# A change to a kernel

A Trainium2 kernel in raw Bass. Each change is traced through the code before it is run; then its result is given, and at the end why.

## The inputs

From the reference program:

~~~python
kernel_name = 'mk_xattn_seq_d4_seqx_r4_f4b385'
~~~

The reference program's inputs, by name, type and shape:

~~~text
x: float32 [8, 112, 256]
ctx_768: float32 [8, 375, 192]
mask_BxS_bf0: bool [8, 112]
mask_BxS2_bf0: bool [8, 375]
L0_xattn_Wq1: float32 [256, 1024]
L0_xattn_Wk1: float32 [256, 1024]
L0_xattn_Wv1: float32 [256, 1024]
L0_xattn_Wo1: float32 [1024, 256]
L0_xattn_bo1: float32 [256]
L0_xattn_Wq2: float32 [256, 1024]
L0_xattn_Wk2: float32 [192, 1024]
L0_xattn_Wv2: float32 [192, 1024]
L0_xattn_Wo2: float32 [1024, 256]
L0_xattn_bo2: float32 [256]
L0_xattn_Wp: float32 [256, 2048]
L0_xattn_bp: float32 [2048]
L0_xattn_Wf: float32 [1024, 256]
L0_xattn_bf: float32 [256]
L0_xattn_g1: float32 [256]
L0_xattn_b1: float32 [256]
L0_xattn_g2: float32 [256]
L0_xattn_b2: float32 [256]
L0_xattn_g3: float32 [256]
L0_xattn_b3: float32 [256]
L1_xattn_wq1: float32 [256, 1024]
L1_xattn_wk1: float32 [256, 1024]
L1_xattn_wv1: float32 [256, 1024]
L1_xattn_wo1: float32 [1024, 256]
L1_xattn_bo1: float32 [256]
L1_xattn_wq2: float32 [256, 1024]
L1_xattn_wk2: float32 [192, 1024]
L1_xattn_wv2: float32 [192, 1024]
L1_xattn_wo2: float32 [1024, 256]
L1_xattn_bo2: float32 [256]
L1_xattn_w_ff1: float32 [256, 2048]
L1_xattn_b_ff1: float32 [2048]
L1_xattn_w_ff2: float32 [1024, 256]
L1_xattn_b_ff2: float32 [256]
L1_xattn_ln1_g: float32 [256]
L1_xattn_ln1_b: float32 [256]
L1_xattn_ln2_g: float32 [256]
L1_xattn_ln2_b: float32 [256]
L1_xattn_ln3_g: float32 [256]
L1_xattn_ln3_b: float32 [256]
L2_xattn_Wq: float32 [256, 1024]
L2_xattn_Wk: float32 [192, 1024]
L2_xattn_Wv: float32 [192, 1024]
L2_xattn_Wo: float32 [1024, 256]
L2_xattn_bo: float32 [256]
L2_xattn_gamma: float32 [256]
L2_xattn_beta: float32 [256]
L3_xattn_ln1_w: float32 [256]
L3_xattn_ln1_b: float32 [256]
L3_xattn_qkv_w: float32 [256, 768]
L3_xattn_qkv_b: float32 [768]
L3_xattn_proj_w: float32 [256, 256]
L3_xattn_proj_b: float32 [256]
L3_xattn_ln2_w: float32 [256]
L3_xattn_ln2_b: float32 [256]
L3_xattn_q_w: float32 [256, 256]
L3_xattn_q_b: float32 [256]
L3_xattn_k_w: float32 [192, 256]
L3_xattn_k_b: float32 [256]
L3_xattn_v_w: float32 [192, 256]
L3_xattn_v_b: float32 [256]
L3_xattn_out_w: float32 [256, 256]
L3_xattn_out_b: float32 [256]
L3_xattn_ln3_w: float32 [256]
L3_xattn_ln3_b: float32 [256]
L3_xattn_mlp1_w: float32 [256, 1024]
L3_xattn_mlp1_b: float32 [1024]
L3_xattn_mlp2_w: float32 [1024, 256]
L3_xattn_mlp2_b: float32 [256]
~~~

## The kernel

This version passes the check below. Parts that the changes do not touch are left out, as marked.

~~~python
from collections import namedtuple
from contextlib import ExitStack
import numpy as np
import concourse.bass as bass
from concourse import mybir
B, T, C = 8, 112, 256
S2, E = 375, 192
SP = S2 + 1
KM = S2 // 3
H = 16
PAIR = 2 * T
NPAIR = B // 2
CHUNK = 4 * T
EPS = 1e-5
MASKED = -1e38
LAG_T, LAG_A = 2, 3
WO_AFTER, LNH_AFTER, LNT_AFTER = 1.1, 2.5, 3.1
NP_, WQ = 4, 512
Stage = namedtuple("Stage", "i self_ small ln res q k v o items loop_items end_items qscale escale nscale")
def make_stages():
    W = 1024
    L0s = dict(i=0, self_=True, small=False, ln=0, res=0, q=(0, 0, W), k=(1, 0, W), v=(2, 0, W), o=(3, 0, C),
# ... lines 23 to 36 left out
FF = namedtuple("FF", "value gate out ln res bias act early late")
FFS = {
    1: FF(2, 3, 0, 2, 2, 0, "erf", ((11, 4), (12, 5), (13, 1)), (14, 2)),
    3: FF(1, 2, 4, 5, 5, 16, "tanh", ((22, 0), (23, 3), (24, 5)), (25, 1)),
    6: FF(None, 5, 1, 9, 9, 32, "erf", (), None),
}
FIRST_ITEMS = ((0, 0), (1, 1), (2, 2), (3, 3))
N_LN = 10
Ev = namedtuple("Ev", "kind st a b par batch n seg prev", defaults=(None,) * 7)
def affine(c0, c1=0):
    return (c0, c1)
def at(c, p, plus=0):
    return c[0] + plus + c[1] * p if c[1] else c[0] + plus
DONE_KINDS = {"q": "q_lo", "k": "k_lo", "v": "v_ready", "wo": "x_ready", "ff2": "x_ready", "lnt": "hT_ready",
              "ffg": "gelu_ready", "ffa": "hid_ready"}
class Shape:
    def __init__(self, st):
        self.G = 4 if st.self_ else 1
        self.NU = H // self.G
        self.HPT = 4 if st.small else 2
        self.NT = H // self.HPT
        self.M = 32 if st.small else 64
        self.keys = T if st.self_ else S2
        self.KT = 1 if st.self_ else 3
        self.krows = T if st.self_ else KM
        self.VH = H * self.M // 512
        self.NV = self.VH * self.KT
        self.NO = 1 if st.small else 2
def build_schedule():
    stages = make_stages()
    shapes = [Shape(s) for s in stages]
    base = {"u": [0], "k": [0], "q": [0], "v": [0], "a": [0], "m": [0]}
    for s, sh in zip(stages, shapes):
# ... lines 70 to 74 left out
        base["m"].append(base["m"][-1] + (B if s.small else 0))
    def kv_pieces(st, tb, tp, with_k, with_q):
        sh = shapes[st.i]
        qs = [Ev("q", st, a=t, batch=tp) for t in range(sh.NT)] if with_q else []
        ks = [Ev("k", st, a=t, batch=tp if st.self_ else tb) for t in range(sh.NT)] if with_k else []
        vs = [Ev("v", st, a=hf, b=m, batch=tb) for hf in range(sh.VH) for m in range(sh.KT)]
        return qs, ks, vs
    def pair_events(st, last):
        sh = shapes[st.i]
        out = []
        def put(time, kind, **kw):
            out.append((time, Ev(kind, st, **kw)))
        for par in range(2):
            t0 = par * sh.NU
            me, nxt, nxt_pair = affine(par, 2), affine(par + 1, 2), affine(1, 1)
            for u in range(sh.NU):
                put(t0 + u, "scores", a=u, par=par, batch=me)
                put(t0 + u + 1, "norm", a=u, par=par, batch=me)
                put(t0 + u + LAG_T + .4, "trans", a=u, par=par, batch=me)
                put(t0 + u + LAG_A + .8, "av", a=u, par=par, batch=me)
                per = sh.NU // sh.NO
                if u % per == per - 1:
                    put(t0 + u + LAG_A + .85, "ao", a=u // per, par=par, batch=me)
            end = t0 + sh.NU - 1 + LAG_A
            put(end + 1 + WO_AFTER, "wo", a=st.res, b=st.res < N_LN - 1, par=par, batch=me)
            put(end + 1 + LNH_AFTER, "lnh", a=st.res + 1, par=par, batch=me)
            put(end + 1 + LNT_AFTER, "lnt", a=st.res + 1, par=par, batch=me)
            if st.i == 0:
                put(t0 + 1.5, "ctx", par=par, batch=me)
            if not (last and par == 1):
                put(t0 + (LAG_A - 2 if st.self_ else LAG_A + 3), "src", par=par, batch=nxt)
                if st.small:
                    put(t0 + sh.NU / 2, "mask", par=par + 1, batch=nxt)
                if st.self_:
                    for hf in range(sh.VH):
                        put(t0 + LAG_A + .2 + .4 * hf, "v", a=hf, b=0, par=par, batch=nxt)
                else:
                    for t in range(sh.NT):
                        ready = (t + 1) * sh.HPT - 1 + .2
                        at_ = max(ready, LAG_A + 4.2 + t) if sh.NT == 8 else ready
                        put(t0 + at_, "k", a=t, par=par, batch=nxt)
                    for m in range(sh.KT):
                        if st.small:
                            put(t0 + 8.6 + 2 * m, "v", a=0, b=m, par=par, batch=nxt)
                        else:
                            put(t0 + LAG_A + 9.6 + 1.5 * m, "v", a=0, b=m, par=par, batch=nxt)
                            put(end + .9 + m, "v", a=1, b=m, par=par, batch=nxt)
            if par == 1 and not last:
                for t in range(sh.NT):
                    if not st.self_:
                        put(t0 + (t + 1) * sh.HPT - 1 + .6, "q", a=t, par=par, batch=nxt_pair)
                    else:
                        step = 1 if st.small else .75
                        put(t0 + .2 + step * t, "q", a=t, par=par, batch=nxt_pair)
                        put(t0 + .55 + step * t, "k", a=t, par=par, batch=nxt_pair)
        for n, (i, slot) in enumerate(st.loop_items):
            put(sh.NU / 4 + n * sh.NU / 2, "w", a=i, b=slot, par=0, batch=affine(0, 1))
        if last:
            n = len(st.end_items) * 4
            for m, (i, slot) in enumerate((i, c) for i in st.end_items for c in range(4)):
                put(LAG_A + 1 + m * (2 * sh.NU - LAG_A - 2) / n, "w", a=i[0], b=i[1], par=0, batch=affine(slot))
        return out
    segments = []
    def prologue(st):
        qs, ks, vs = kv_pieces(st, affine(0), affine(0), True, True)
        zero = [Ev("zero", st, batch=affine(0))] if st.small and st.self_ else []
        mask = [Ev("mask", st, par=0, batch=affine(0))] if st.small else []
        return zero + mask + [e for pair in zip(qs, ks) for e in pair] + vs
    def in_turn(events, t0=0.0, step=1.0):
        return [(t0 + step * i, e) for i, e in enumerate(events)]
    segs = []
    first = [Ev("w", stages[0], a=i, b=s, batch=affine(c)) for i, s in FIRST_ITEMS[:2] for c in range(4)]
    for b in range(B):
        first.append(Ev("ln0", stages[0], a=0, par=b % 2, batch=affine(b)))
        first.append(Ev("lnh", stages[0], a=0, par=b % 2, batch=affine(b)))
        first.append(Ev("lnt", stages[0], a=0, par=b % 2, batch=affine(b)))
        if b == 1:
            first += [Ev("w", stages[0], a=i, b=s, batch=affine(c)) for i, s in FIRST_ITEMS[2:] for c in range(4)]
    first.append(Ev("src", stages[0], batch=affine(0)))
    first += prologue(stages[0])
    segs.append((0, 1, in_turn(first)))
    for st in stages:
        L = 2 * shapes[st.i].NU
        normal = pair_events(st, False)
        now = [(t, e) for t, e in normal if t < L]
        left = [(t - L, e._replace(par=e.par - 2, batch=(e.batch[0] - e.batch[1], e.batch[1]))) for t, e in normal if t >= L]
        segs.append((0, 1, now))
        segs.append((1, 3, now + left))
        final = pair_events(st, True) + left
        direct = st.i not in FFS and st.i + 1 < len(stages)
        follow = prologue(stages[st.i + 1]) if direct and st.self_ else []
        if follow:
            final += [(L - .5, Ev("src", follow[0].st, batch=affine(0)))]
            kv = [e for e in follow if e.kind != "v"]
            final += in_turn(kv, L + .2, .4) + in_turn([e for e in follow if e.kind == "v"], L + LAG_A + 2.2, .4)
        segs.append((3, 4, final))
        ev = []
        if st.res + 2 < N_LN:
            ev.append(Ev("bo", st, a=st.res + 2, par=0, batch=affine(0)))
        if st.i in FFS:
            ff = FFS[st.i]
            for c in range(2):
                for t in range(8):
                    ev.append(Ev("ffg", st, a=t, b=c))
                    if ff.value is not None:
                        ev.append(Ev("ffa", st, a=t, b=c))
                    if c == 0 and ff.early and t < 6:
                        ev += [Ev("w", st, a=i, b=s, batch=affine(q))
                               for i, s in ff.early[t // 2:t // 2 + 1] for q in (2 * (t % 2), 2 * (t % 2) + 1)]
                for j in range(4):
                    b = 4 * c + j
                    ev.append(Ev("ff2", st, a=ff.res, b=j, par=b % 2, batch=affine(b)))
                    if ff.res < N_LN - 1 and j:
                        ev.append(Ev("lnh", st, a=ff.res + 1, par=(b - 1) % 2, batch=affine(b - 1)))
                        ev.append(Ev("lnt", st, a=ff.res + 1, par=(b - 1) % 2, batch=affine(b - 1)))
                if ff.res < N_LN - 1:
                    ev.append(Ev("lnh", st, a=ff.res + 1, par=1, batch=affine(4 * c + 3)))
                    ev.append(Ev("lnt", st, a=ff.res + 1, par=1, batch=affine(4 * c + 3)))
            if ff.res + 2 < N_LN:
                ev.append(Ev("bo", st, a=ff.res + 2, par=0, batch=affine(0)))
            if ff.late:
                ev += [Ev("w", st, a=ff.late[0], b=ff.late[1], batch=affine(q)) for q in range(4)]
        if st.i + 1 < len(stages) and not follow:
            ev.append(Ev("src", stages[st.i + 1], batch=affine(0)))
            ev += prologue(stages[st.i + 1])
        if ev:
            segs.append((3, 4, in_turn(ev)))
    def made_by(e):
        sh = shapes[e.st.i]
        b0, b1 = e.batch or (0, 0)
        if e.kind in ("q", "k"):
            n = affine(base[e.kind][e.st.i] + sh.NT * b0 + e.a + 1, sh.NT * b1)
        elif e.kind == "v":
            n = affine(base["v"][e.st.i] + sh.NV * b0 + e.a * sh.KT + e.b + 1, sh.NV * b1)
        elif e.kind in ("wo", "ff2", "lnt"):
            n = affine(8 * e.a + b0 + 1, b1)
        else:
            n = affine(16 * sorted(FFS).index(e.st.i) + 8 * e.b + e.a + 1)
        return DONE_KINDS[e.kind], n
# ... lines 214 to 226 left out
        before = {k: affine(made[k] - made_here[k] * p0 * looped, made_here[k] * looped) for k in made}
# ... lines 228 to 265 left out
ITEM_OF = {
# ... lines 267 to 270 left out
FF_ITEMS = {1: (8, 9, 10), 3: (19, 20, 21), 6: (None, 30, 31)}
def program(nc, x_in, ctxT, wts, lnp, bo, bff, bsm, mask_s, mask_x, out):
    F32, F32R, I32, U8 = mybir.dt.float32, mybir.dt.float32r, mybir.dt.int32, mybir.dt.uint8
    ACT, ALU, AX = mybir.ActivationFunctionType, mybir.AluOpType, mybir.AxisListType
    stages, shapes, base, segments, item_done = build_schedule()
    with ExitStack() as ctx:
        def sb(name, shape, dt=F32):
            return ctx.enter_context(nc.sbuf_tensor(name, shape, dt))
        def sem(name):
            return ctx.enter_context(nc.semaphore(name))
        x = sb("x", [T, B, C])
        hT_hi, hT_lo = sb("hT_hi", [128, 2, B * T], F32R), sb("hT_lo", [128, 2, B * T], F32R)
        W = sb("W", [128, 6, 2, 2048], F32R)
        wraw = sb("wraw", [128, 2, WQ])
        KS = sb("KS", [128, H, SP], F32R)
        V = sb("V", [128, 3, 1024])
        QH, QL = sb("QH", [128, H, PAIR], F32R), sb("QL", [128, H, PAIR], F32R)
        AOT_hi, AOT_lo = sb("AOT_hi", [128, 8, T], F32R), sb("AOT_lo", [128, 8, T], F32R)
        P = sb("P", [128, NP_, CHUNK])
        PT = sb("PT", [128, 2, CHUNK])
        src = sb("src", [128, 3 * SP], F32R)
# ... lines 292 to 303 left out
        bn6, mv = sb("bn6", [T, 6]), sb("mv", [T, 2, 2])
        ve, rstd, mhalf = sb("ve", [T, 2]), sb("rstd", [T, 2]), sb("mhalf", [T, 1])
        ctx_split = nc.dram_tensor("ctx_split", [B, 128, 3 * SP], F32).ap()
        def bank(name):
            return ctx.enter_context(nc.psum_tensor(name, [128, 512], F32))
        pS = [bank("pS0"), bank("pS1")]
        pT = [bank("pT0"), bank("pT1")]
        pO = [bank("pO0"), bank("pO1")]
        pG = [bank("pG0"), bank("pG1")]
        consts_in = sem("consts_in")
        x_in_sem = sem("x_in_sem")
        bo_in = sem("bo_in")
        craw_in = sem("craw_in")
        ctx_out = sem("ctx_out")
        src_in = sem("src_in")
        mask_in = [sem("mask_in0"), sem("mask_in1")]
        wraw_in = [sem("wraw_in0"), sem("wraw_in1")]
        out_done = sem("out_done")
        const_ready = sem("const_ready")
        ident0 = sem("ident0")
        w_hi, w_lo = sem("w_hi"), sem("w_lo")
# ... lines 325 to 327 left out
        scored = sem("scored")
# ... lines 329 to 337 left out
        q_zero = sem("q_zero")
# ... lines 339 to 344 left out
        ln_stats, ln_mv = sem("ln_stats"), sem("ln_mv")
        ln_ve, ln_rstd = sem("ln_ve"), sem("ln_rstd")
        ln_h = sem("ln_h")
        hT_hi_ready, ln_full, hT_ready = sem("hT_hi_ready"), sem("ln_full"), sem("hT_ready")
        mask_f, mask_ready = sem("mask_f"), sem("mask_ready")
        block = ctx.enter_context(nc.Block())
        def unit(e, p, u=None):
            sh = shapes[e.st.i]
            u = e.a if u is None else u
            return at(affine(base["u"][e.st.i] + e.par * sh.NU + u, 2 * sh.NU), p)
        def unit_ring(e, u=None):
            return (e.a if u is None else u) % 4
        def of_batch(e, p, per):
            return at(affine(per * e.batch[0], per * e.batch[1]), p)
        def k_tiles_before(e, p):
            sh = shapes[e.st.i]
            step = sh.NT if e.st.self_ else 2 * sh.NT
            off = 0 if e.st.self_ else e.par * sh.NT
            return at(affine(base["k"][e.st.i] + off, step), p)
        def wait(eng, s, n):
            if type(n) is int and n <= 0:
                return
            eng.wait_ge(s, n)
        def wait_apart(eng, s, n):
            if type(n) is not int:
                n = eng.to_reg(n)
            elif n <= 0:
                return
            eng.wait_ge(const_ready, 1)
            eng.wait_ge(s, n)
        def side(e):
            return e.par % 2
        def v_column(e, parity):
            return 512 * parity if e.st.small and not e.st.self_ else 0
        def bank_of(e):
            return e.n[0] % 2
        def walk(eng, emit, delays={}):
            for p0, p1, timed in segments:
                events = [e for _, e in sorted(timed, key=lambda x: x[0] + delays.get(x[1].kind, 0))]
                if p1 - p0 > 1:
                    with eng.Fori(p0, p1) as p:
                        for e in events:
                            emit(e, p)
                else:
                    for e in events:
                        emit(e, p0)
        def w_view(slot, hl, col, n):
            return W[:, slot, hl, col:col + n]
        def hidden(buf):
            return buf[:, :, :].rearrange("p h n -> p (h n)")[:, 0:8 * CHUNK].rearrange("p (t n) -> p t n", t=8)
        def k_rewritable(e, p):
            st = e.st
            sh = shapes[st.i]
            if e.batch[1] == 0:
                return base["u"][st.i]
            last_unit = (e.a * sh.HPT + sh.HPT - 1) // sh.G
            if e.kind == "q" or st.self_:
                return at(affine(base["u"][st.i] + (2 * e.batch[0] - 1) * sh.NU + last_unit + 1, 2 * sh.NU), p)
            return at(affine(base["u"][st.i] + (e.batch[0] - 1) * sh.NU + last_unit + 1, 2 * sh.NU), p)
        def ff_before(st):
            done = [FFS[i].res for i in FFS if i < st.i]
            return 8 * (max(done) + 1) if done else 0
        def gelu_buf(i):
            return P[:, :, :].rearrange("p a n -> p (a n)")[:, i * CHUNK:(i + 1) * CHUNK]
        @block.sync
        def _(sp):
            sp.dma_start(lnp_sb[:, :, :, :], lnp).then_inc(consts_in, 16)
            sp.dma_start(bff_sb[:, :], bff).then_inc(consts_in, 16)
            sp.dma_start(bsm_sb[:, :, :], bsm).then_inc(consts_in, 16)
            sp.dma_start(x[:, :, :], x_in).then_inc(x_in_sem, 16)
            for i in range(2):
                sp.dma_start(bo_b[:, i, :], bo[i:i + 1, :].broadcast_to([T, C])).then_inc(bo_in, 16)
            def emit(e, p):
                st = e.st
                if e.kind == "w":
                    buf = e.n[0] % 2
                    if e.n[1] or e.n[0] > 1:
                        wait_apart(sp, w_lo, at(e.n, p, -1))
                    col = at(affine(e.batch[0] * WQ, e.batch[1] * WQ), p)
                    sp.dma_start(wraw[:, buf, :], wts[e.a, :, bass.ds(col, WQ)]).then_inc(wraw_in[buf], 16)
                elif e.kind == "src":
                    wait_apart(sp, v_ready, base["v"][st.i] + of_batch(e, p, shapes[st.i].NV))
                    sh = shapes[st.i]
                    if st.self_:
                        wait_apart(sp, hT_ready, 8 * st.ln + of_batch(e, p, 1) + 1)
                        sv = src[:, 0:4 * T].bitcast(F32).rearrange("p (a k t) -> p a k t", a=2, k=2)
                        tok = of_batch(e, p, T)
                        sp.dma_start(sv[:, 0, :, :], hT_hi[:, :, bass.ds(tok, T)].bitcast(F32)).then_inc(src_in, 16)
                        sp.dma_start(sv[:, 1, :, :], hT_lo[:, :, bass.ds(tok, T)].bitcast(F32)).then_inc(src_in, 16)
                    else:
                        wait_apart(sp, k_lo, base["k"][st.i] + of_batch(e, p, sh.NT))
                        sp.wait_ge(ctx_out, 16 * (B - 1) if st.i == 1 and e.batch == affine(0) else 16 * B)
                        n = 3 * SP // 2
                        for h in range(2):
                            sp.dma_start(src[:, h * n:(h + 1) * n].bitcast(F32),
                                         ctx_split[bass.ds(of_batch(e, p, 1), 1), :, h * n:(h + 1) * n]
                                         .rearrange("a p n -> (a p) n")).then_inc(src_in, 16)
                elif e.kind == "mask":
                    words = shapes[st.i].keys // 4 if st.self_ else SP // 4
                    wait_apart(sp, maxed, base["u"][st.i] if e.batch[1] == 0 else unit(e, p, -shapes[st.i].NU))
                    msrc = mask_s if st.self_ else mask_x
                    sp.dma_start(mask_words[:, side(e), 0:words],
                                 msrc[bass.ds(of_batch(e, p, 1), 1), :].broadcast_to([T, words])).then_inc(mask_in[side(e)], 16)
                elif e.kind == "ctx":
                    b = of_batch(e, p, 1)
                    wait_apart(sp, ctx_lo, b)
                    wait_apart(sp, ctx_lo2, b)
                    sp.dma_start(craw[:, :, :], ctxT[:, bass.ds(b, 1), :, :].rearrange("p b k t -> p (b k) t")).then_inc(craw_in, 16)
                    wait_apart(sp, ctx_lo, b + 1)
                    wait_apart(sp, ctx_lo2, b + 1)
                    sp.dma_start(ctx_split[bass.ds(b, 1), :, :].rearrange("a p n -> (a p) n"),
                                 cst[:, :, :].rearrange("p a n -> p (a n)")).then_inc(ctx_out, 16)
                if e.kind == "ff2" and st.i == 6:
                    sp.wait_ge(x_ready, 8 * e.a + e.batch[0] + 1)
                    b = e.batch[0]
                    sp.dma_start(out[:, b, :], x[:, b, :]).then_inc(out_done, 16)
                if e.kind == "bo":
                    sp.wait_ge(x_ready, 8 * (e.a - 1))
                    sp.dma_start(bo_b[:, e.a % 2, :], bo[e.a:e.a + 1, :].broadcast_to([T, C])).then_inc(bo_in, 16)
            walk(sp, emit)
            sp.wait_ge(out_done, 16 * B)
        @block.tensor
        def _(pe):
            def mm(o, l, r, first, last):
                return nc.tensor.matmul(o, l, r, start=first, stop=last)
            def accumulate(o, passes):
                for i, (l, r) in enumerate(passes):
                    ins = mm(o, l, r, i == 0, i == len(passes) - 1)
                return ins
            done = {"q_lo": q_lo, "k_lo": k_lo, "v_ready": v_ready, "x_ready": x_ready, "hT_ready": hT_ready,
                    "gelu_ready": gelu_ready, "hid_ready": hid_ready}
            def piece_start(e, p):
                for name, n in e.prev or ():
                    if n != affine(0):
                        wait(pe, done[name], at(n, p))
            seen = set()
            def weights_ready(item):
                if item not in seen:
                    seen.add(item)
                    pe.wait_ge(w_lo, item_done[item])
            pe.wait_ge(const_ready, 1)
            def emit(e, p):
# ... lines 487 to 527 left out
                elif e.kind == "scores":
                    U = unit(e, p)
# ... lines 530 to 547 left out
                elif e.kind == "trans":
                    U = unit(e, p)
# ... lines 550 to 555 left out
                elif e.kind == "av":
                    U = unit(e, p)
# ... lines 558 to 560 left out
                    if e.a % per == 0:
                        A = at(affine(base["a"][st.i] + e.par * sh.NO + o, 2 * sh.NO), p)
# ... lines 563 to 621 left out
        def _(act):
            act.wait_ge(consts_in, 48)
            def emit(e, p):
# ... lines 625 to 627 left out
                if e.kind == "q":
# ... lines 629 to 639 left out
                    else:
                        act.activation(QH[0:64, 2 * e.a, :], g[0:64, 0:PAIR], ACT.Copy, scale=st.qscale)
                        act.activation(QH[64:128, 2 * e.a + 1, :], g[64:128, 0:PAIR], ACT.Copy, scale=st.qscale).then_inc(q_hi, 1)
                        act.activation(QH[0:64, 2 * e.a + 1, :], g[64:128, 0:PAIR], ACT.Copy, scale=st.qscale).then_inc(q_dup, 1)
                elif e.kind == "k":
                    n = PAIR if st.self_ else SP
                    act.wait_ge(pieces, at(e.n, p, 1))
                    wait(act, scored, k_rewritable(e, p))
                    if e.batch[1] == 0:
                        wait(act, x_ready, ff_before(st))
# ... lines 650 to 655 left out
                elif e.kind == "v":
# ... lines 657 to 668 left out
                    col = e.a * 512 + v_column(e, e.batch[0] % 2)
                    act.activation(V[0:sh.krows, slot, col:col + 512], g[0:sh.krows, :], ACT.Copy).then_inc(v_ready, 1)
                elif e.kind == "scores":
                    U = unit(e, p)
                    act.wait_ge(maxed, U + 1)
                    if not st.small:
                        wait(act, transposed, U - NP_ + 1)
                    for i in range(sh.G):
                        n = sh.keys
# ... lines 678 to 682 left out
                elif e.kind == "trans":
                    U = unit(e, p)
# ... lines 685 to 688 left out
                elif e.kind == "ao":
                    per = sh.NU // sh.NO
                    act.wait_ge(attended, unit(e, p, (e.a + 1) * per - 1) + 1)
                    wait(act, x_ready, 8 * st.res + of_batch(e, p, 1))
                    ob = pO[e.a if sh.NO == 2 else side(e)]
                    if st.small:
# ... lines 695 to 707 left out
                elif e.kind == "ffg":
                    ff = FFS[st.i]
                    N = 16 * sorted(FFS).index(st.i) + 8 * e.b + e.a
# ... lines 711 to 721 left out
                            act.wait_ge(attended, base["u"][st.i + 1])
                    fn = ACT.Gelu if ff.act == "erf" else ACT.Gelu_apprx_tanh
                    act.activation(o, g[:, 0:CHUNK], fn, bias=bff_sb[:, col:col + 1]).then_inc(gelu_ready, 1)
            walk(act, emit, dict(scores=.65, trans=.1, q=.15, k=.15, v=.15, ao=.2, lnt=.2))
        @block.vector
        def _(dve):
            dve.wait_ge(consts_in, 48)
            dve.wait_ge(const_ready, 1)
            def split_w(e, p):
                buf = e.n[0] % 2
                dve.wait_ge(wraw_in[buf], at(affine(16 * (e.n[0] // 2 + 1), 16 * (e.n[1] // 2)), p))
                wait(dve, pieces, at(e.seg, p))
                col = at(affine(e.batch[0] * WQ, e.batch[1] * WQ), p)
                dve.tensor_copy(W[:, e.b, 0, bass.ds(col, WQ)], wraw[:, buf, :]).then_inc(w_hi, 1)
            def layer_norm(e, p, group):
                n = 8 * group + of_batch(e, p, 1)
                xb = x[:, bass.ds(of_batch(e, p, 1), 1), :].rearrange("p a n -> p (a n)")
                if group:
                    wait_apart(dve, x_ready, n - 7)
                dve.bn_stats(bn6[:, :], xb).then_inc(ln_stats, 1)
                wait_apart(dve, ln_stats, n + 1)
                dve.bn_aggr(mv[:, side(e), :], bn6[:, :]).then_inc(ln_mv, 1)
            def residual(e, p, ps):
                r = 8 * e.a + of_batch(e, p, 1)
                xb = x[:, bass.ds(of_batch(e, p, 1), 1), :].rearrange("p a n -> p (a n)")
                dve.wait_ge(bo_in, 16 * (e.a + 1) if e.a else 32)
                wait(dve, x_ready, r)
                dve.tensor_tensor(tmp[0:T, :], ps, bo_b[:, e.a % 2, :], ALU.add).then_inc(res_tmp, 1)
                dve.wait_ge(res_tmp, r + 1)
                dve.tensor_tensor(xb, xb, tmp[0:T, :], ALU.add).then_inc(x_ready, 1)
            def emit(e, p):
# ... lines 753 to 755 left out
                g = pG[bank_of(e)] if isp else None
                if e.kind == "w":
                    split_w(e, p)
                elif e.kind == "ln0":
                    if e.batch[0] == 0:
                        dve.wait_ge(x_in_sem, 16)
                    layer_norm(e, p, 0)
                elif e.kind == "q":
                    Q = at(affine(base["q"][st.i] + sh.NT * e.batch[0] + e.a, sh.NT * e.batch[1]), p)
# ... lines 765 to 772 left out
                    else:
                        D = at(affine(base["q"][st.i] + sh.NT * e.batch[0] + e.a, sh.NT * e.batch[1]), p)
                        dve.wait_ge(q_dup, D + 1)
                        if st.i == 0 and e.batch[1] == 0:
                            dve.wait_ge(q_zero, 1)
                        dve.scalar_tensor_tensor(QL[0:64, 2 * e.a, :], g[0:64, 0:PAIR], st.qscale,
                                                 QH[0:64, 2 * e.a, :].bitcast(F32), ALU.mult, ALU.subtract)
                        dve.scalar_tensor_tensor(QL[64:128, 2 * e.a + 1, :], g[64:128, 0:PAIR], st.qscale,
                                                 QH[64:128, 2 * e.a + 1, :].bitcast(F32), ALU.mult, ALU.subtract)
                        dve.tensor_copy(QH[64:128, 2 * e.a, :], QH[0:64, 2 * e.a, :].bitcast(F32)).then_inc(q_lo, 1)
                elif e.kind == "k":
                    n = PAIR if st.self_ else SP
                    K = at(affine(base["k"][st.i] + sh.NT * e.batch[0] + e.a, sh.NT * e.batch[1]), p)
                    dve.wait_ge(k_hi, K + 1)
                    if st.small:
                        dve.scalar_tensor_tensor(KS[:, 4 + e.a, 0:n], g[:, 0:n], bsm_sb[:, 1 if st.self_ else 4, e.a:e.a + 1],
                                                 KS[:, e.a, 0:n].bitcast(F32), ALU.add, ALU.subtract).then_inc(k_lo, 1)
                    else:
                        dve.tensor_tensor(KS[64:128, 2 * e.a, 0:n], g[0:64, 0:n], KS[0:64, 2 * e.a, 0:n].bitcast(F32), ALU.subtract)
                        dve.tensor_tensor(KS[0:64, 2 * e.a + 1, 0:n], g[64:128, 0:n], KS[64:128, 2 * e.a + 1, 0:n].bitcast(F32),
                                          ALU.subtract).then_inc(k_lo, 1)
                elif e.kind == "scores":
                    U = unit(e, p)
                    r = unit_ring(e)
                    (wait_apart if st.small else wait)(dve, scored, U + 1)
                    ps = pS[e.a % 2][0:T, 0:sh.G * sh.keys]
                    if not st.small:
# ... lines 800 to 820 left out
                elif e.kind == "norm":
                    U = unit(e, p)
# ... lines 823 to 825 left out
                elif e.kind == "ao":
                    A = at(affine(base["a"][st.i] + e.par * sh.NO + e.a, 2 * sh.NO), p)
# ... lines 828 to 847 left out
                elif e.kind == "lnh":
# ... lines 849 to 851 left out
                    dve.tensor_scalar(hn[:, side(e), :], xb, mv[:, side(e), 0:1], rstd[:, side(e):side(e) + 1],
                                      ALU.subtract, ALU.mult).then_inc(ln_h, 1)
                elif e.kind == "lnt":
                    n = 8 * e.a + of_batch(e, p, 1)
# ... lines 856 to 862 left out
                    dve.tensor_tensor(hT_lo[:, :, bass.ds(tok, T)], full[:, :, :], hT_hi[:, :, bass.ds(tok, T)].bitcast(F32),
                                      ALU.subtract).then_inc(hT_ready, 1)
                elif e.kind in ("ffg", "ffa"):
                    ff = FFS[st.i]
# ... lines 867 to 869 left out
                    N = 16 * k + 8 * e.b + e.a
# ... lines 871 to 879 left out
                    if e.b == 0 and e.a == 0:
                        dve.wait_ge(scored, base["u"][st.i + 1])
                    if e.b == 1 and e.a == 0:
                        dve.wait_ge(x_ready, 8 * ff.res + 4)
                    hid = PT[:, N % 2, :]
                    dve.tensor_copy(hidden(KS)[:, e.a, :], hid).then_inc(hid_hi, 1)
                    dve.wait_ge(hid_hi, N + 1)
                    dve.tensor_tensor(hidden(QH)[:, e.a, :], hid, hidden(KS)[:, e.a, :].bitcast(F32), ALU.subtract).then_inc(hid_lo, 1)
            walk(dve, emit, dict(scores=.3, norm=.35, q=.3, k=.3, ao=.3, wo=.2, lnt=.3, w=.3))
        @block.gpsimd
        def _(pool):
            pool.memset(ident[:, :], 0.0).then_inc(ident0, 1)
# ... lines 892 to 898 left out
            pool.wait_ge(ident0, 4)
            pool.memset(QL[:, :, :].bitcast(F32), 0.0).then_inc(q_zero, 1)
            def rstd_of(e, p, group):
                n = 8 * group + of_batch(e, p, 1)
                wait_apart(pool, ln_mv, n + 1)
                pool.tensor_scalar(ve[:, side(e):side(e) + 1], mv[:, side(e), 1:2], EPS, None, ALU.add).then_inc(ln_ve, 1)
                pool.wait_ge(ln_ve, n + 1)
                pool.tensor_tensor(rstd[:, side(e):side(e) + 1], ve[:, side(e):side(e) + 1], mhalf[:, :], ALU.pow).then_inc(ln_rstd, 1)
            def emit(e, p):
                st = e.st
                sh = shapes[st.i]
                if e.kind == "zero":
                    pool.wait_ge(scored, base["u"][st.i])
                    pool.memset(QH[:, :, :].bitcast(F32), 0.0).then_inc(q_zero, 1)
                    pool.memset(QL[:, :, :].bitcast(F32), 0.0).then_inc(q_zero, 1)
                elif e.kind == "w":
                    wait_apart(pool, w_hi, at(e.n, p, 1))
                    buf = e.n[0] % 2
                    col = at(affine(e.batch[0] * WQ, e.batch[1] * WQ), p)
                    pool.tensor_tensor(W[:, e.b, 1, bass.ds(col, WQ)], wraw[:, buf, :],
                                       W[:, e.b, 0, bass.ds(col, WQ)].bitcast(F32), ALU.subtract).then_inc(w_lo, 1)
                elif e.kind == "norm":
                    U = unit(e, p)
                    r = unit_ring(e)
                    wait_apart(pool, recip, U + 1)
                    for i in range(sh.G):
                        n = sh.keys
                        o = P[0:T, r, i * n:(i + 1) * n]
                        ins = pool.tensor_scalar(o, o, rinv[:, r, i:i + 1], st.nscale, ALU.mult, ALU.mult)
                    ins.then_inc(normed, 1)
                elif e.kind == "ln0":
                    rstd_of(e, p, 0)
                elif e.kind in ("wo", "ff2") and e.a < N_LN - 1:
                    rstd_of(e, p, e.a + 1)
                elif e.kind == "ctx":
                    b = of_batch(e, p, 1)
                    wait_apart(pool, craw_in, 16 * b + 16)
                    wait_apart(pool, ctx_out, 16 * b)
                    for i in range(2):
                        ins = pool.tensor_scalar(cst[:, 2 * i, :].bitcast(F32R), craw[:, i, :], 1.0, 1.0, ALU.mult, ALU.mult)
                    ins.then_inc(ctx_hi, 1)
                    wait_apart(pool, ctx_hi, b + 1)
                    pool.tensor_tensor(cst[:, 1, :].bitcast(F32R), craw[:, 0, :], cst[:, 0, :], ALU.subtract).then_inc(ctx_lo, 1)
                elif e.kind == "mask":
                    m = at(affine(base["m"][st.i] + e.batch[0], e.batch[1]), p)
                    keys = sh.keys
                    wait_apart(pool, mask_in[side(e)], at(affine(8 * base["m"][st.i] + 16 * (e.par // 2 + 1), 16 * (e.batch[1] // 2)), p))
                    wait_apart(pool, maxed, base["u"][st.i] if e.batch[1] == 0 else unit(e, p, -sh.NU))
                    mf = maskf[:, side(e), 0:keys]
                    ins = pool.tensor_scalar(mf, mask_words[:, side(e), :].bitcast(U8)[:, 0:keys], MASKED, 1.0, ALU.mult, ALU.mult).then_inc(mask_f, 1)
                    wait_apart(pool, mask_f, m + 1)
                    if st.self_:
                        pool.tensor_tensor(mf, mf, causal[:, :], ALU.add).then_inc(mask_ready, 1)
                    else:
                        pool.tensor_scalar(mf, mf, 1.0, 1.0, ALU.mult, ALU.mult).then_inc(mask_ready, 1)
            walk(pool, emit, dict(norm=.4, wo=.5, w=.3))
def pack_weights(g):
    def k256(w):
        return w.reshape(2, 128, 1024).transpose(1, 0, 2).reshape(128, 2048)
    def k192(w):
        return np.concatenate([w[:128], np.concatenate([w[128:], w[128:]], 0)], 1)
    def o1024(w):
        return w.reshape(8, 128, 256).transpose(1, 0, 2).reshape(128, 2048)
    def pad_heads(w):
        k = w.shape[0]
        return np.concatenate([w.reshape(k, 16, 16), np.zeros((k, 16, 16), w.dtype)], 2).reshape(k, 512)
    def pad_rows(w):
        return np.concatenate([w.reshape(16, 16, 256), np.zeros((16, 16, 256), w.dtype)], 1).reshape(4, 128, 256) \
            .transpose(1, 0, 2).reshape(128, 1024)
    def tiles(w):
        return w.reshape(2, 128, w.shape[1]).transpose(1, 0, 2).reshape(128, 2 * w.shape[1])
    L0, L1, L2, L3 = ("L%d_xattn_" % i for i in range(4))
    qkv = g[L3 + "qkv_w"]
    items = [k256(g[L0 + "Wq1"]), k256(g[L0 + "Wk1"]), k256(g[L0 + "Wv1"]), o1024(g[L0 + "Wo1"]),
             k256(g[L0 + "Wq2"]), k192(g[L0 + "Wk2"]), k192(g[L0 + "Wv2"]), o1024(g[L0 + "Wo2"]),
             k256(g[L0 + "Wp"][:, :1024]), k256(g[L0 + "Wp"][:, 1024:]), o1024(g[L0 + "Wf"]),
             k256(g[L1 + "wq1"]), k256(g[L1 + "wk1"]), k256(g[L1 + "wv1"]), o1024(g[L1 + "wo1"]),
             k256(g[L1 + "wq2"]), k192(g[L1 + "wk2"]), k192(g[L1 + "wv2"]), o1024(g[L1 + "wo2"]),
             k256(g[L1 + "w_ff1"][:, :1024]), k256(g[L1 + "w_ff1"][:, 1024:]), o1024(g[L1 + "w_ff2"]),
             k256(g[L2 + "Wq"]), k192(g[L2 + "Wk"]), k192(g[L2 + "Wv"]), o1024(g[L2 + "Wo"]),
             k256(np.concatenate([pad_heads(qkv[:, :256]), pad_heads(qkv[:, 256:512])], 1)),
             np.concatenate([tiles(pad_heads(qkv[:, 512:])), pad_rows(g[L3 + "proj_w"])], 1),
             np.concatenate([tiles(pad_heads(g[L3 + "q_w"])), pad_rows(g[L3 + "out_w"])], 1),
             np.concatenate([k192(pad_heads(g[L3 + "k_w"])), k192(pad_heads(g[L3 + "v_w"]))], 1),
             k256(g[L3 + "mlp1_w"]), o1024(g[L3 + "mlp2_w"])]
    return np.stack(items)
def kernel(**inputs):
# ... lines 986 to 989 left out
    def cols(v):
        return v.reshape(-1, 128).T
    def small(v):
        return cols(np.concatenate([v.reshape(16, 16), np.zeros((16, 16), v.dtype)], 1).reshape(512))
    def words(m):
        m = np.ascontiguousarray(m).view(np.uint8)
        return np.concatenate([m, np.zeros((B, -m.shape[1] % 4), np.uint8)], 1).view(np.int32)
    norms = [(L0 + "g1", L0 + "b1"), (L0 + "g2", L0 + "b2"), (L0 + "g3", L0 + "b3"),
             (L1 + "ln1_g", L1 + "ln1_b"), (L1 + "ln2_g", L1 + "ln2_b"), (L1 + "ln3_g", L1 + "ln3_b"),
             (L2 + "gamma", L2 + "beta"), (L3 + "ln1_w", L3 + "ln1_b"), (L3 + "ln2_w", L3 + "ln2_b"), (L3 + "ln3_w", L3 + "ln3_b")]
    lnp = np.stack([np.stack([cols(g[a]), cols(g[b])]) for a, b in norms]).transpose(2, 0, 1, 3)
    bo = np.stack([g[n] for n in (L0 + "bo1", L0 + "bo2", L0 + "bf", L1 + "bo1", L1 + "bo2", L1 + "b_ff2", L2 + "bo",
                                  L3 + "proj_b", L3 + "out_b", L3 + "mlp2_b")])
# ... lines 1003 to 1014 left out
    aps = [nc.dram_tensor(k, v.shape, mybir.dt.from_np(v.dtype), kind="ExternalInput").ap() for k, v in arrays.items()]
    out = nc.dram_tensor("out", (T, B, C), mybir.dt.float32, kind="ExternalOutput").ap()
# ... lines 1017 to 1020 left out
~~~

## The check

Each version is built for the chip and then run in the instruction-level simulator with its race detector on. The run must end, and the outputs must be finite and agree with the reference within bounds. A version can fail by a data race, a semaphore race, a deadlock, NaN or inf, wrong values, a read of memory that it has not written, or a refusal by the build. The simulator fills memory that was never written with NaN and refuses most reads of bytes that still belong to an earlier tile.

## Change 1, to the kernel above

~~~diff
--- before.py
+++ after.py
@@ -14,6 +14,7 @@
 EPS = 1e-5
 MASKED = -1e38
 LAG_T, LAG_A = 2, 3
+FOLLOW_STEP = .4
 WO_AFTER, LNH_AFTER, LNT_AFTER = 1.1, 2.5, 3.1
 NP_, WQ = 4, 512
 Stage = namedtuple("Stage", "i self_ small ln res q k v o items loop_items end_items qscale escale nscale")
@@ -41,6 +42,7 @@
     6: FF(None, 5, 1, 9, 9, 32, "erf", (), None),
 }
 FIRST_ITEMS = ((0, 0), (1, 1), (2, 2), (3, 3))
+FIRST_CHUNKS = 12
 N_LN = 10
 Ev = namedtuple("Ev", "kind st a b par batch n seg prev", defaults=(None,) * 7)
 def affine(c0, c1=0):
@@ -143,62 +145,82 @@
     def in_turn(events, t0=0.0, step=1.0):
         return [(t0 + step * i, e) for i, e in enumerate(events)]
     segs = []
-    first = [Ev("w", stages[0], a=i, b=s, batch=affine(c)) for i, s in FIRST_ITEMS[:2] for c in range(4)]
-    for b in range(B):
-        first.append(Ev("ln0", stages[0], a=0, par=b % 2, batch=affine(b)))
-        first.append(Ev("lnh", stages[0], a=0, par=b % 2, batch=affine(b)))
-        first.append(Ev("lnt", stages[0], a=0, par=b % 2, batch=affine(b)))
-        if b == 1:
-            first += [Ev("w", stages[0], a=i, b=s, batch=affine(c)) for i, s in FIRST_ITEMS[2:] for c in range(4)]
-    first.append(Ev("src", stages[0], batch=affine(0)))
-    first += prologue(stages[0])
+    def load(st, item, slot):
+        return [Ev("w", st, a=item, b=slot, batch=affine(c)) for c in range(4)]
+    def norm_of(st, group, b):
+        return [Ev(kind, st, a=group, par=b % 2, batch=affine(b)) for kind in ("lnh", "lnt")]
+    s0 = stages[0]
+    qs, ks, vs = kv_pieces(s0, affine(0), affine(0), True, True)
+    w_first = [load(s0, i, slot) for i, slot in FIRST_ITEMS]
+    ln_first = [Ev("ln0", s0, a=0, par=b, batch=affine(b)) for b in range(2)] + norm_of(s0, 0, 0) + norm_of(s0, 0, 1)
+    first = ln_first[:2] + w_first[0][:1] + ln_first[2:4] + w_first[0][1:2] + ln_first[4:] + w_first[0][2:] + w_first[1] + w_first[2]
+    first.append(Ev("src", s0, batch=affine(0)))
+    first += prologue(s0)
     segs.append((0, 1, in_turn(first)))
+    ln_rest = []
+    for b in range(2, B):
+        t = .25 + (b - 2) * 1.2
+        ln_rest.append((t, Ev("ln0", s0, a=0, par=b % 2, batch=affine(b))))
+        ln_rest += [(t + .5, norm_of(s0, 0, b)[0]), (t + 1.0, norm_of(s0, 0, b)[1])]
+    ln_rest += [(1.2 + c, e) for c, e in enumerate(w_first[3])]
     for st in stages:
         L = 2 * shapes[st.i].NU
         normal = pair_events(st, False)
         now = [(t, e) for t, e in normal if t < L]
         left = [(t - L, e._replace(par=e.par - 2, batch=(e.batch[0] - e.batch[1], e.batch[1]))) for t, e in normal if t >= L]
-        segs.append((0, 1, now))
+        segs.append((0, 1, now + (ln_rest if st.i == 0 else [])))
         segs.append((1, 3, now + left))
         final = pair_events(st, True) + left
-        direct = st.i not in FFS and st.i + 1 < len(stages)
-        follow = prologue(stages[st.i + 1]) if direct and st.self_ else []
-        if follow:
-            final += [(L - .5, Ev("src", follow[0].st, batch=affine(0)))]
-            kv = [e for e in follow if e.kind != "v"]
-            final += in_turn(kv, L + .2, .4) + in_turn([e for e in follow if e.kind == "v"], L + LAG_A + 2.2, .4)
+        after = stages[st.i + 1] if st.i + 1 < len(stages) else None
+        follow = prologue(after) if after else []
+        qk = [e for e in follow if e.kind in ("q", "k", "zero", "mask")]
+        v_first = [e for e in follow if e.kind == "v"]
+        src_first = Ev("src", after, batch=affine(0)) if after else None
+        bias_next = Ev("bo", st, a=st.res + 2, par=0, batch=affine(0)) if st.res + 2 < N_LN else None
+        drain = L + LAG_A + .85
+        if bias_next:
+            final.append((drain + 5, bias_next))
+        if st.i not in FFS:
+            final += [(L - .5, src_first)]
+            final += in_turn(qk, L + .2, FOLLOW_STEP) + in_turn(v_first, max(drain, L + .2 + FOLLOW_STEP * (len(qk) - 2)), .4)
+            segs.append((3, 4, final))
+            continue
+        ff = FFS[st.i]
+        glu = ff.value is not None
+        def first_product(c, t0, step):
+            out = []
+            for t in range(8):
+                out.append((t0 + t * step, Ev("ffg", st, a=t, b=c)))
+                if glu:
+                    out.append((t0 + (t + .5) * step, Ev("ffa", st, a=t, b=c)))
+            return out
+        def norms(c, t0, step):
+            out = []
+            if ff.res < N_LN - 1:
+                for j in range(4):
+                    lnh, lnt = norm_of(st, ff.res + 1, 4 * c + j)
+                    out += [(t0 + step * j, lnh), (t0 + step * j + .6 * step, lnt)]
+            return out
+        final += first_product(0, drain + .02, .8)
         segs.append((3, 4, final))
         ev = []
-        if st.res + 2 < N_LN:
-            ev.append(Ev("bo", st, a=st.res + 2, par=0, batch=affine(0)))
-        if st.i in FFS:
-            ff = FFS[st.i]
-            for c in range(2):
-                for t in range(8):
-                    ev.append(Ev("ffg", st, a=t, b=c))
-                    if ff.value is not None:
-                        ev.append(Ev("ffa", st, a=t, b=c))
-                    if c == 0 and ff.early and t < 6:
-                        ev += [Ev("w", st, a=i, b=s, batch=affine(q))
-                               for i, s in ff.early[t // 2:t // 2 + 1] for q in (2 * (t % 2), 2 * (t % 2) + 1)]
-                for j in range(4):
-                    b = 4 * c + j
-                    ev.append(Ev("ff2", st, a=ff.res, b=j, par=b % 2, batch=affine(b)))
-                    if ff.res < N_LN - 1 and j:
-                        ev.append(Ev("lnh", st, a=ff.res + 1, par=(b - 1) % 2, batch=affine(b - 1)))
-                        ev.append(Ev("lnt", st, a=ff.res + 1, par=(b - 1) % 2, batch=affine(b - 1)))
-                if ff.res < N_LN - 1:
-                    ev.append(Ev("lnh", st, a=ff.res + 1, par=1, batch=affine(4 * c + 3)))
-                    ev.append(Ev("lnt", st, a=ff.res + 1, par=1, batch=affine(4 * c + 3)))
-            if ff.res + 2 < N_LN:
-                ev.append(Ev("bo", st, a=ff.res + 2, par=0, batch=affine(0)))
-            if ff.late:
-                ev += [Ev("w", st, a=ff.late[0], b=ff.late[1], batch=affine(q)) for q in range(4)]
-        if st.i + 1 < len(stages) and not follow:
-            ev.append(Ev("src", stages[st.i + 1], batch=affine(0)))
-            ev += prologue(stages[st.i + 1])
-        if ev:
-            segs.append((3, 4, in_turn(ev)))
+        for n, (i, slot) in enumerate(ff.early):
+            ev += [(n * 3.0 + .6 * c, e) for c, e in enumerate(load(st, i, slot))]
+        for c in range(2):
+            t0 = 8.0 * c
+            ev += [(t0 + .1 + j, Ev("ff2", st, a=ff.res, b=j, par=j % 2, batch=affine(4 * c + j))) for j in range(4)]
+            if c == 0:
+                ev += first_product(1, t0 + 3.6, .5)
+        ev += norms(0, 1.9, 1.0)
+        if ff.res + 2 < N_LN:
+            ev.append((12.5, Ev("bo", st, a=ff.res + 2, par=0, batch=affine(0))))
+        if ff.late:
+            ev += [(12.6 + .1 * c, e) for c, e in enumerate(load(st, *ff.late))]
+        ev += norms(1, 9.9, 1.0)
+        if after:
+            ev.append((8.3 if after.self_ else 0.0, src_first))
+            ev += in_turn(qk, 12.2, .2) + in_turn(v_first, 12.3 + .2 * len(qk), .2)
+        segs.append((3, 4, ev))
     def made_by(e):
         sh = shapes[e.st.i]
         b0, b1 = e.batch or (0, 0)
@@ -310,6 +332,17 @@
         pT = [bank("pT0"), bank("pT1")]
         pO = [bank("pO0"), bank("pO1")]
         pG = [bank("pG0"), bank("pG1")]
+        def raw(e):
+            n = e.n[0]
+            if n < FIRST_CHUNKS and e.n[1] == 0:
+                return n % 4, (wraw[:, n % 4, :] if n % 4 < 2 else
+                               P[:, :, :].rearrange("p a n -> p (a n)")[:, (n % 4 - 2) * WQ:(n % 4 - 1) * WQ])
+            return n % 2, wraw[:, n % 2, :]
+        def raw_count(e):
+            n, step = e.n
+            if n < FIRST_CHUNKS and step == 0:
+                return affine(16 * (n // 4 + 1))
+            return affine(16 * ((n - FIRST_CHUNKS) // 2 + 1 + FIRST_CHUNKS // 4), 16 * (step // 2))
         consts_in = sem("consts_in")
         x_in_sem = sem("x_in_sem")
         bo_in = sem("bo_in")
@@ -317,7 +350,7 @@
         ctx_out = sem("ctx_out")
         src_in = sem("src_in")
         mask_in = [sem("mask_in0"), sem("mask_in1")]
-        wraw_in = [sem("wraw_in0"), sem("wraw_in1")]
+        wraw_in = [sem("wraw_in%d" % i) for i in range(4)]
         out_done = sem("out_done")
         const_ready = sem("const_ready")
         ident0 = sem("ident0")
@@ -417,11 +450,10 @@
             def emit(e, p):
                 st = e.st
                 if e.kind == "w":
-                    buf = e.n[0] % 2
-                    if e.n[1] or e.n[0] > 1:
-                        wait_apart(sp, w_lo, at(e.n, p, -1))
+                    buf, view = raw(e)
+                    wait_apart(sp, w_lo, at(e.n, p, -3 if e.n[0] < FIRST_CHUNKS and not e.n[1] else -1))
                     col = at(affine(e.batch[0] * WQ, e.batch[1] * WQ), p)
-                    sp.dma_start(wraw[:, buf, :], wts[e.a, :, bass.ds(col, WQ)]).then_inc(wraw_in[buf], 16)
+                    sp.dma_start(view, wts[e.a, :, bass.ds(col, WQ)]).then_inc(wraw_in[buf], 16)
                 elif e.kind == "src":
                     wait_apart(sp, v_ready, base["v"][st.i] + of_batch(e, p, shapes[st.i].NV))
                     sh = shapes[st.i]
@@ -671,6 +703,8 @@
                 elif e.kind == "scores":
                     U = unit(e, p)
                     act.wait_ge(maxed, U + 1)
+                    if type(U) is int and U == 0:
+                        act.wait_ge(w_lo, FIRST_CHUNKS)
                     if not st.small:
                         wait(act, transposed, U - NP_ + 1)
                     for i in range(sh.G):
@@ -722,20 +756,25 @@
                             act.wait_ge(attended, base["u"][st.i + 1])
                     fn = ACT.Gelu if ff.act == "erf" else ACT.Gelu_apprx_tanh
                     act.activation(o, g[:, 0:CHUNK], fn, bias=bff_sb[:, col:col + 1]).then_inc(gelu_ready, 1)
-            walk(act, emit, dict(scores=.65, trans=.1, q=.15, k=.15, v=.15, ao=.2, lnt=.2))
+            walk(act, emit, dict(scores=.65, trans=.1, q=.15, k=.15, v=.15, ao=.2, lnt=.2, ffg=.15))
         @block.vector
         def _(dve):
             dve.wait_ge(consts_in, 48)
             dve.wait_ge(const_ready, 1)
             def split_w(e, p):
-                buf = e.n[0] % 2
-                dve.wait_ge(wraw_in[buf], at(affine(16 * (e.n[0] // 2 + 1), 16 * (e.n[1] // 2)), p))
+                buf, view = raw(e)
+                dve.wait_ge(wraw_in[buf], at(raw_count(e), p))
                 wait(dve, pieces, at(e.seg, p))
                 col = at(affine(e.batch[0] * WQ, e.batch[1] * WQ), p)
-                dve.tensor_copy(W[:, e.b, 0, bass.ds(col, WQ)], wraw[:, buf, :]).then_inc(w_hi, 1)
+                dve.tensor_copy(W[:, e.b, 0, bass.ds(col, WQ)], view).then_inc(w_hi, 1)
+                if e.n[0] < FIRST_CHUNKS and not e.n[1]:
+                    dve.wait_ge(w_hi, e.n[0] + 1)
+                    dve.tensor_tensor(W[:, e.b, 1, bass.ds(col, WQ)], view, W[:, e.b, 0, bass.ds(col, WQ)].bitcast(F32),
+                                      ALU.subtract).then_inc(w_lo, 1)
             def layer_norm(e, p, group):
                 n = 8 * group + of_batch(e, p, 1)
                 xb = x[:, bass.ds(of_batch(e, p, 1), 1), :].rearrange("p a n -> p (a n)")
+                wait_apart(dve, ln_mv, n)
                 if group:
                     wait_apart(dve, x_ready, n - 7)
                 dve.bn_stats(bn6[:, :], xb).then_inc(ln_stats, 1)
@@ -756,6 +795,9 @@
                 g = pG[bank_of(e)] if isp else None
                 if e.kind == "w":
                     split_w(e, p)
+                elif e.kind == "zero":
+                    dve.wait_ge(scored, base["u"][st.i])
+                    dve.memset(QH[:, :, :].bitcast(F32), 0.0).then_inc(q_zero, 1)
                 elif e.kind == "ln0":
                     if e.batch[0] == 0:
                         dve.wait_ge(x_in_sem, 16)
@@ -885,7 +927,7 @@
                     dve.tensor_copy(hidden(KS)[:, e.a, :], hid).then_inc(hid_hi, 1)
                     dve.wait_ge(hid_hi, N + 1)
                     dve.tensor_tensor(hidden(QH)[:, e.a, :], hid, hidden(KS)[:, e.a, :].bitcast(F32), ALU.subtract).then_inc(hid_lo, 1)
-            walk(dve, emit, dict(scores=.3, norm=.35, q=.3, k=.3, ao=.3, wo=.2, lnt=.3, w=.3))
+            walk(dve, emit, dict(scores=.3, norm=.35, q=.3, k=.3, ao=.3, wo=.2, lnt=.3, w=.3, ffg=.3, ffa=.3, ff2=.2))
         @block.gpsimd
         def _(pool):
             pool.memset(ident[:, :], 0.0).then_inc(ident0, 1)
@@ -909,11 +951,12 @@
                 sh = shapes[st.i]
                 if e.kind == "zero":
                     pool.wait_ge(scored, base["u"][st.i])
-                    pool.memset(QH[:, :, :].bitcast(F32), 0.0).then_inc(q_zero, 1)
                     pool.memset(QL[:, :, :].bitcast(F32), 0.0).then_inc(q_zero, 1)
                 elif e.kind == "w":
+                    buf = e.n[0] % 2
+                    if e.n[0] < FIRST_CHUNKS and not e.n[1]:
+                        return
                     wait_apart(pool, w_hi, at(e.n, p, 1))
-                    buf = e.n[0] % 2
                     col = at(affine(e.batch[0] * WQ, e.batch[1] * WQ), p)
                     pool.tensor_tensor(W[:, e.b, 1, bass.ds(col, WQ)], wraw[:, buf, :],
                                        W[:, e.b, 0, bass.ds(col, WQ)].bitcast(F32), ALU.subtract).then_inc(w_lo, 1)
@@ -951,7 +994,7 @@
                         pool.tensor_tensor(mf, mf, causal[:, :], ALU.add).then_inc(mask_ready, 1)
                     else:
                         pool.tensor_scalar(mf, mf, 1.0, 1.0, ALU.mult, ALU.mult).then_inc(mask_ready, 1)
-            walk(pool, emit, dict(norm=.4, wo=.5, w=.3))
+            walk(pool, emit, dict(norm=.4, wo=.5, ff2=.5, w=.3))
 def pack_weights(g):
     def k256(w):
         return w.reshape(2, 128, 1024).transpose(1, 0, 2).reshape(128, 2048)
~~~

### Trace

1. The hunks, in order.
- `FOLLOW_STEP = .4` and `FIRST_CHUNKS = 12` are new constants.
- Schedule: `first` keeps norms 0 and 1 and twelve weight chunks. `ln_rest` (norms 2..7, item 3) moves into stage 0's p=0 segment. The next stage's q/k/zero/mask/v now go into every non-FF final segment. `first_product(0, ...)` moves into the final segment of FF stages, and the FF tail gets explicit times.
- `raw`/`raw_count`: the first twelve chunks rotate over `wraw` 0, 1 and two 512-column pieces of `P`; `wraw_in` becomes four semaphores.
- SP `w`: the wait becomes `w_lo >= n-3` for n<12.
- Act: unit 0 waits for `w_lo >= 12`; `ffg` gets delay .15.
- DVE: `split_w` also does the low part of the first twelve; `layer_norm` waits on `ln_mv`; `zero` clears `QH`; new delays.
- Pool: loses the `QH` memset and chunks 0..11; `ff2` gets delay .5.

2. Staging bounds. `P` is [128, 4, 448], 1792 columns; `(n % 4 - 2) * WQ` gives 0:512 and 512:1024. Both lie inside and are fp32 like `wraw`.

3. Is a staging buffer rewritten too soon? n=4 waits for `w_lo >= 1`, so chunk 0 is done. n=11 waits for 8, so chunk 7 is done. n=12 uses buffer 0, last held by chunk 8, and waits for 11. n=13 waits for 12, past chunk 9. For n=0..3 the count is at most 0 and `wait_apart` returns; those buffers are fresh. Closed.

4. Counts. Buffer 0 takes chunks 0, 4, 8: 16, 32, 48. n=12 gives 16*(0+1+3)=64. n=13 on buffer 1 gives 64, n=14 gives 80. If a loop event has e.n=(16,2), the count is 96+16p: at p=1 chunk 18 needs 112, and 16*(6//2+4)=112. Floor division and an even step keep this true. Each buffer's next load waits for its predecessor's low part, so no two DMAs on one `wraw_in` overlap.

5. Who else writes `P` early? Act's first exponentials do. `unit` at p=0 is the Python integer 0, so `act.wait_ge(w_lo, FIRST_CHUNKS)` is emitted. Twelve reads of staging are then complete. Pool's norm and PE's transposes follow Act's writes.

6. `w_lo` has two incrementing engines. Can a wait for 12 be met by Pool? Pool's first increment is chunk 12 and needs `w_hi >= 13`, from a DVE copy placed after DVE's low part of chunk 11. The Trainium skill's VectorE page says DVE is strict FIFO and the next op waits for the pipe to drain. The thirteenth increment therefore follows the twelfth. The high-part read on DVE has its own wait, `dve.wait_ge(w_hi, e.n[0] + 1)`. Closed.

7. Norm buffers in `ln_rest`. ln0(2) at .25 rewrites `mv` side 0 after DVE's lnh(0), which sits in the previous segment. b=3 at 1.45 follows lnh(1). For b≥4, ln0(b) is 1.9 after lnh(b-2). `bn6` is protected by `wait_apart(dve, ln_mv, n)`, since the aggregate that reads it has then completed; n=0 emits nothing. Last lnt is at 7.25, before L=8, and stage 0's first `wo` is at 8.1, in a later segment.

8. Are hT columns there in time? Pair 1's q begins at 4.2 and needs batches 2 and 3, whose lnt are at 1.25 and 2.45. SP's src waits for `hT_ready` by batch: at time 5, batch 2, count 3. PE's wait for q/k is in left-out lines. The passing code already starts stage 1's q while the last pair's lnt is pending, so a wait for the whole group would have stopped it; the exact line stays unseen.

9. FF product in the final segment, stage 1: L=32, last av at 34.8, drain 35.85, first ffg at 35.87. Does gelu or hidden data overwrite live attention data? PE issues ffg after all trans and av, and matmuls complete in program order, so a consumer of ffg's PSUM result comes after PE's reads of `P` and `PT`. `KS`/`QH` reuse has `dve.wait_ge(scored, base["u"][st.i + 1])`. Input needs norm batches 0..3, finished pairs earlier.

10. Possible deadlock over pG. Around wo at 36.1 the neighbours are ffg 35.87 and ffa 36.27; DVE takes wo at 36.3 and ffa at 36.57, in PE's order. Around lnt 38.1: ffa 37.87 (DVE 38.17), lnt (DVE 38.4), ffg 38.27 (Act 38.42). With two banks, taking the pieces in PE's order as here does not block. In stage 0's p=0 segment, lnt 6.05 ties k 6.05; Act may take k first, but both banks hold completed pieces. No cycle.

11. FF tail. ff2 at .1+j, DVE at .3+j; lnh at 1.9+j; ff2(j+2) on DVE at 2.3+j, so `mv`/`rstd` sides are read before rewriting. The second half matches: 9.9+j against 10.3+j. Second-half hidden writes from 3.6 have `x_ready >= 8*ff.res+4`. Next-stage k at 12.2 and later has `wait(act, x_ready, ff_before(st))`. Late load into slot 2 comes on DVE at 12.9, after the last residual at 11.3, so PE's use of it is over.

12. Stage 4 to 5 now overlaps. src at 31.5 waits for all stage 4 `v_ready`; the last v pieces follow all k pieces on PE, so `src` is free. Zero at 32.2 waits for all `scored`; Pool still owes norm of unit 31 at 32.4. Does PE need that to score unit 31? Its bank needs unit 29's exponentials, which need transposes through unit 26, normed earlier. No cycle. Mask at 32.6 follows.

13. `q_zero` now gets one increment from DVE (`QH`) and one from Pool (`QL`), unordered. A consumer waiting for 3 needs all. A consumer of `QH` waiting only for 2 would be ambiguous. Small-q consumers in Act and DVE are left out. The printed `q_zero >= 1` is satisfied only by the initial memset, long before. Open but no printed fault.

14. bo order. Stage 1: a=3 at 40.85 waits for `x_ready >= 16`, after wo at 36.1; a=4 at 12.5 of the tail waits for 24. The order of a stays increasing, as `16 * (e.a + 1)` requires.

15. Weighing: no printed line yields a fault. The riskiest new access is the DMA of raw weights into `P`, closed by `act.wait_ge(w_lo, FIRST_CHUNKS)` together with the n-3 wait. The remaining risk is the unseen `q_zero` threshold, a semaphore race if it is 2, and unseen hT waits. The forecast is a pass.

Verdict before the run: it passes the check (chance of passing: 71 in 100).

### Result

The version passed the check.

## Why change 1 passed

A near version failed with a data race:

~~~text
RaceCondition: Single-core race (core 0)
READ(mv) without proper synchronization with prior op WRITE(mv) which is DVE instruction #1016, but this READ is only synchronized with DVE instructions through #1015.
Prior Instruction I-24310 : DVE BNStatsAggregate wait:S[ln_stats]>=27 out=[dt.float32@mv_set:[[4, 112], [1, 2]]] in=[dt.float32@bn6_set:[[6, 112], [1, 6]]]  update:S[ln_mv]++1
[cut]
~~~

From that version to this one:

~~~diff
--- before.py
+++ after.py
@@ -212,10 +212,10 @@
             if c == 0:
                 ev += first_product(1, t0 + 3.6, .5)
-        ev += norms(0, 2.35, 1.0)
+        ev += norms(0, 1.9, 1.0)
         if ff.res + 2 < N_LN:
             ev.append((12.5, Ev("bo", st, a=ff.res + 2, par=0, batch=affine(0))))
         if ff.late:
             ev += [(12.6 + .1 * c, e) for c, e in enumerate(load(st, *ff.late))]
-        ev += norms(1, 10.35, 1.0)
+        ev += norms(1, 9.9, 1.0)
         if after:
             ev.append((8.3 if after.self_ else 0.0, src_first))
~~~

The easiest place to break was `mv` in the feed-forward tail. It has two sides, chosen by `e.par % 2`, so batches j and j+2 share one. `bn_aggr(mv[:, side(e), :], ...)` for j+2 must come after `lnh` of j has read that side. No printed wait asks for `lnh` of j; only DVE's issue order puts it first, and the wait on `ln_stats` before `bn_aggr` then covers its read.

With the DVE delay `ff2=.2`, `ff2` of j+2 sorts at .1 + (j+2) + .2 = 2.3+j. `ev += norms(0, 1.9, 1.0)` puts `lnh` of j at 1.9+j, ahead of it. `norms(1, 9.9, 1.0)` does the same against 10.3+j.

The near version used 2.35 and 10.35, so the aggregate came first. Its message names a BNStatsAggregate with `S[ln_stats]>=27`. Since `layer_norm` waits for n+1, n is 26 = 8*3+2: group 3, batch 2, in the tail whose `ff.res` is 2. The reader is not named; it is likely `lnh` of batch 0, at 2.35 against 2.3. It was synchronized only through #1015, while the new writer was #1016. The rule comes from the message: a DVE read of bytes that DVE wrote needs a wait or an explicit drain that covers the latest DVE write of them. Beyond the missing wait, that `lnh` would take batch 2's statistics for batch 0. The effect on a chip is not run.

The trace in hindsight. Step 11 decided it: `lnh` at 1.9+j against `ff2(j+2)` at 2.3+j, and 9.9+j against 10.3+j, is exactly the order that the near version lost.

Step 12 is false in "transposes through unit 26": for unit 29, `wait(act, transposed, U - NP_ + 1)` asks for a count of 26, which is units 0 through 25. Its conclusion stands.

Step 6 is false in "VectorE page says DVE is strict FIFO": the TensorE and PSUM pages state that, and the VectorE page adds that a next op that is not held starts earlier.

Steps 8 and 13 rested on left-out waits. The pass settles, for the simulator only, that neither the hT waits nor the `q_zero` threshold fails there. Step 15 ranked staging in `P` as riskiest; the near run points to `mv`.

To carry over. When a schedule gives events explicit times, add each engine's delay and check, for every two-sided buffer without a semaphore on reuse whose reader and writer are on one engine, that the reader of batch j still sorts before the writer of batch j+2 and that a wait or an explicit drain between them covers the read.
